# A change to a kernel

A Trainium2 kernel in raw Bass. Each change is traced through the code before it is run; then its result is given, and at the end why.

## The inputs

The reference program's inputs, by name, type and shape:

~~~text
L0_attn_x: float32 [8, 1024, 256]
L0_attn_w_qkva: float32 [768, 256]
L0_attn_gamma: float32 [256]
L0_ffn_router_w: float32 [256, 8]
L0_ffn_w0_kernel: float32 [8, 256, 1368]
L0_ffn_w1_kernel: float32 [8, 256, 1368]
L0_ffn_wo_kernel: float32 [8, 1368, 256]
~~~

## The kernel

This version passes the check below.

~~~python
from contextlib import ExitStack
import numpy as np
import concourse.bass as bass
from concourse import mybir
F32 = mybir.dt.float32
F32R = mybir.dt.float32r
BF16 = mybir.dt.bfloat16
I32 = mybir.dt.int32
ALU = mybir.AluOpType
ACT = mybir.ActivationFunctionType
AXX = mybir.AxisListType.X
P = 128
PREPARE = 6
LN_EPS = 1e-5
NORM_MIN = 1e-12
FREE_SCATTER = 2
FREE_MUL = 2
FREE_DOWN = 3
FREE_ROWS = 2
class Turn:
    def __init__(self, value, least=None):
        self.value = value
        self.fixed = least is None
        self.least = value if least is None else least
    def plus(self, n):
        return Turn(self.value + n, None if self.fixed else self.least + n)
    @property
    def parity(self):
        return self.least % 2
    def count(self, per, more):
        return self.value * per + more
def wait(eng, sem, turn, per, more):
    least = turn.least * per + more
    if turn.fixed and least <= 0:
        return
    assert least > 0
    eng.wait_ge(sem, turn.count(per, more))
class Chain:
    def __init__(self, eng, sem, per):
        self.eng, self.sem, self.per = eng, sem, per
    def begin(self, turn, done=0):
        self.turn, self.n = turn, done
    def link(self, instruction):
        self.n += 1
        instruction.then_inc(self.sem, 1)
        wait(self.eng, self.sem, self.turn, self.per, self.n)
    def end(self):
        assert self.n == self.per, (self.n, self.per)
def build(nc, x_in, w_qkva, gamma_in, router_in, w0_in, w1_in, wo_in, out):
    G, S, D = x_in.shape
    E, _, H = w0_in.shape
    CAP = (2 * S // E + 3) // 4 * 4
    KD = D // P
    TILES = S // P
    HT = TILES // 2
    T = HT * P
    NCH = 3 * D // P
    HC = -(-H // P)
    HLAST = H - (HC - 1) * P
    ROW = D + 4
    GT1, GT2, EX1, TOK = D, D + 1, D + 2, D + 3
    ESLOTS = G * CAP
    NSLOT = E * ESLOTS
    FT = ESLOTS // T
    FJ = T // P
    BATCH = 2
    NTOK = G * S
    WCOL = 2 * KD * P + D
    STAGES = 4
    XSLOTS = 3
    XG = TILES * D
    assert (G, KD, TILES, FT, T, FJ) == (8, 2, 8, 4, 512, 4) and E * 16 <= P
    slots = nc.dram_tensor("slots", [NSLOT + 2 * S, ROW], F32, kind="Internal").ap()
    sums = nc.dram_tensor("sums", [NTOK + T, D], F32, kind="Internal").ap()
    with ExitStack() as ctx:
        def sb(name, shape, dt=F32):
            return ctx.enter_context(nc.sbuf_tensor(name, shape, dt))
        def sem(name):
            return ctx.enter_context(nc.semaphore(name))
        ROWS2 = 2 * FJ * ROW
        xring = sb("xring", [P, 2 * XG + ROWS2])
        assert ROWS2 >= XG
        rows = sb("rows", [P, 2, TILES, ROW])
        xn = sb("xn", [P, HT, D])
        xThi = sb("xThi", [P, 2, KD, T], F32R)
        xTlo = sb("xTlo", [P, 2, KD, T], F32R)
        wThi = sb("wThi", [P, KD, 3 * D], F32R)
        wTlo = sb("wTlo", [P, KD, 3 * D], F32R)
        sig = sb("sig", [P, KD, T])
        y = sb("y", [P, 2, KD, T])
        z = sb("z", [P, 2, KD, T])
        x2nT = sb("x2nT", [P, KD, T])
        fill = sb("fill", [P, FJ, ROW])
        whi = sb("whi", [P, HC, WCOL], F32R)
        wlo = sb("wlo", [P, HC, WCOL], F32R)
        stage = sb("stage", [P, STAGES, WCOL])
        hhi = sb("hhi", [P, 3, T], F32R)
        hlo = sb("hlo", [P, 3, T], F32R)
        ident = sb("ident", [P, P])
        before = sb("before", [P, P], BF16)
        ones = sb("ones", [P, P], BF16)
        router = sb("router", [P, KD, E])
        gamma = sb("gamma", [P, KD])
        halves = sb("halves", [P, 2, 2, HT])
        rank = sb("rank", [P, E])
        dump = sb("dump", [P, 2 * TILES])
        slotbase = sb("slotbase", [P, 1])
        tokid = sb("tokid", [P, TILES])
        expert_no = sb("expert_no", [P, 1])
        st1 = sb("st1", [P, 2, HT, 6])
        mv1 = sb("mv1", [P, 2, HT, 2])
        ve1 = sb("ve1", [P, 2, 2, HT])
        pw1 = sb("pw1", [P, 2, 2, HT])
        nrm = sb("nrm", [P, 2, HT])
        rec = sb("rec", [P, 2, HT])
        sc1 = sb("sc1", [P, 2, HT])
        nb1 = sb("nb1", [P, 2, HT])
        st2 = sb("st2", [P, 2, HT, 6])
        mv2 = sb("mv2", [P, 2, HT, 2])
        ve2 = sb("ve2", [P, 2, HT])
        sc2 = sb("sc2", [P, 2, HT])
        nb2 = sb("nb2", [P, 2, HT])
        mx = sb("mx", [P, TILES])
        dl = sb("dl", [P, TILES, E])
        ex = sb("ex", [P, TILES, E])
        sm = sb("sm", [P, TILES])
        rs = sb("rs", [P, TILES])
        raw = sb("raw", [P, TILES, E])
        eq = sb("eq", [P, TILES, E])
        gate = sb("gate", [P, 2, TILES])
        top = sb("top", [P, 2, TILES])
        mask = sb("mask", [P, 2, TILES, E], BF16)
        cnt1 = sb("cnt1", [P, E])
        pos = sb("pos", [P, 2, TILES, E])
        psel = sb("psel", [P, 2, TILES])
        keep = sb("keep", [P, 2, TILES])
        slotf = sb("slotf", [P, 2, TILES])
        sloti = sb("sloti", [P, 2, 2, TILES], I32)
        gsel = sb("gsel", [P, 2, FJ])
        gslot = sb("gslot", [P, 2, FJ])
        wraw = rows[:, 0].rearrange("p j c -> p (j c)")[:, 0:NCH * D].rearrange("p (c d) -> p c d", c=NCH)
        rows2 = xring[:, 2 * XG:2 * XG + ROWS2].rearrange("p (b j c) -> p b j c", b=2, j=FJ)
        ysb = xring[:, 0:2 * FJ * D].rearrange("p (b j c) -> p b j c", b=2, j=FJ)
        gel = sig
        hf = y[:, 0]
        bank = [ctx.enter_context(nc.psum_tensor(f"bank{i}", [P, 512], F32)) for i in range(8)]
        tA = bank[0:2]
        pa, pkv, pq = bank[2], bank[3], bank[4]
        tC = bank[5:7]
        lg = bank[7][:, 0:TILES * E]
        cum = bank[7][:, 128:128 + 2 * TILES * E]
        tot = bank[7][:, 384:384 + E]
        up = [bank[2:4], bank[5:7]]
        yb = [bank[4], bank[7]]
        x_loaded = [sem(f"x_loaded{h}") for h in range(2)]
        consts_loaded = sem("consts_loaded")
        wq_loaded = sem("wq_loaded")
        consts_made = sem("consts_made")
        fill_made = sem("fill_made")
        fill_id = sem("fill_id")
        prefilled = [sem(f"prefilled{i}") for i in range(2)]
        sums_tail = sem("sums_tail")
        wq_t = sem("wq_t")
        wq_hi = sem("wq_hi")
        wq_lo = sem("wq_lo")
        consts_raw = sem("consts_raw")
        stats_chain1 = sem("stats_chain1")
        fac_chain1 = sem("fac_chain1")
        stats_chain2 = sem("stats_chain2")
        choose_chain = sem("choose_chain")
        place_chain = sem("place_chain")
        gate_chain = sem("gate_chain")
        stats1 = sem("stats1")
        pow1 = sem("pow1")
        fac1 = sem("fac1")
        norm1 = sem("norm1")
        t1 = sem("t1")
        split_hi = sem("split_hi")
        split_lo = sem("split_lo")
        a_done = sem("a_done")
        kv_done = sem("kv_done")
        q_done = sem("q_done")
        sig_done = sem("sig_done")
        scan_done = sem("scan_done")
        z_done = sem("z_done")
        back = sem("back")
        x1_done = sem("x1_done")
        stats2 = sem("stats2")
        pow2 = sem("pow2")
        fac2 = sem("fac2")
        norm2 = sem("norm2")
        x1_stored = [sem(f"x1_stored{h}") for h in range(2)]
        t2 = sem("t2")
        x2nT_done = sem("x2nT_done")
        logits = sem("logits")
        shifted = sem("shifted")
        exps = sem("exps")
        masks = sem("masks")
        counted = sem("counted")
        routed = sem("routed")
        scattered = [sem(f"scattered{h}") for h in range(2)]
        scatter_done = [sem(f"scatter_done{h}") for h in range(2)]
        w_staged = [sem(f"w_staged{i}") for i in range(STAGES)]
        w_hi0 = sem("w_hi0")
        w_split0 = sem("w_split0")
        w_hi = sem("w_hi")
        w_split = sem("w_split")
        rows_loaded = [sem(f"rows_loaded{i}") for i in range(2)]
        ft = sem("ft")
        fx_hi = sem("fx_hi")
        fx_lo = sem("fx_lo")
        gate_done = sem("gate_done")
        up0 = sem("up0")
        up1 = sem("up1")
        gelu_done = sem("gelu_done")
        mul_done = sem("mul_done")
        h_hi = sem("h_hi")
        h_lo = sem("h_lo")
        down = sem("down")
        y_read = sem("y_read")
        added = sem("added")
        rows_free = sem("rows_free")
        apart = {eng: sem(f"apart{i}") for i, eng in enumerate((nc.sync, nc.vector, nc.gpsimd))}
        out_stored = sem("out_stored")
        block = ctx.enter_context(nc.Block())
        def stand_apart(eng):
            eng.sem_inc(apart[eng], 1)
        def xslot(g, h, j, n=1):
            at = (g.value % XSLOTS) * XG + (h * HT + j) * D
            return xring[:, bass.ds(at, n * D)]
        def pipeline(eng, stage_fn):
            for i in range(-2, 2):
                stage_fn(Turn(i))
            with eng.Fori(2, G - 2, 2) as i:
                stage_fn(Turn(i, 2))
                stage_fn(Turn(i + 1, 3))
            for i in range(G - 2, G + 2):
                stage_fn(Turn(i))
        def live(i, ahead):
            return True if not i.fixed else 0 <= i.value + ahead < G
        def experts(eng, fn):
            with eng.Fori(0, E - 1) as e:
                fn(Turn(e, 0), False)
            fn(Turn(E - 1), True)
        def weight_loads(sync, e, hc):
            n = P if hc < HC - 1 else HLAST
            c = slice(hc * P, hc * P + n)
            s = hc % STAGES
            ev = e.value
            for k, w in enumerate((w0_in, w1_in)):
                src = w[bass.ds(ev, 1), :, c].rearrange("o (k p) h -> p (o k) h", p=P)
                dst = stage[:, s, k * KD * P:(k + 1) * KD * P].rearrange("p (k h) -> p k h", k=KD)[:, :, 0:n]
                sync.dma_start(dst, src).then_inc(w_staged[s], 16)
            sync.dma_start(stage[0:n, s, 2 * KD * P:WCOL],
                           wo_in[bass.ds(ev, 1), c, :].rearrange("o h m -> h (o m)")).then_inc(w_staged[s], 16)
        per_stage = [len(range(s, HC, STAGES)) for s in range(STAGES)]
        first_chunks = {-1: range(0, 2), 0: range(2, 6), 1: range(6, HC)}
        def staged(eng, e, hc):
            s = hc % STAGES
            wait(eng, w_staged[s], e, 48 * per_stage[s], 48 * (hc // STAGES + 1))
        def chunk_before(hc):
            return hc - STAGES if hc >= STAGES else max(c for c in range(HC) if c % STAGES == hc) - HC
        @block.sync
        def _(sync):
            def wait_apart(signal, turn, per, more):
                wait(sync, signal, turn, per, more)
                if not turn.fixed:
                    stand_apart(sync)
            def ring_half(g, h):
                at = (g.value % XSLOTS) * XG + h * HT * D
                return xring[:, bass.ds(at, HT * D)].rearrange("p (j c) -> p j c", j=HT)
            def load_x(g, h):
                if not g.fixed or g.value >= XSLOTS:
                    wait_apart(x1_stored[h], g, 16, -16 * (XSLOTS - 1))
                    wait_apart(norm2, g, 2, -2 * XSLOTS + h + 1)
                wait_apart(x_loaded[h], g, 16, 0)
                sync.dma_start(
                    ring_half(g, h),
                    x_in[bass.ds(g.value, 1), h * T:(h + 1) * T, :].rearrange("o (j p) c -> p (o j) c", p=P),
                ).then_inc(x_loaded[h], 16)
            def store_x1(g, h):
                wait_apart(x1_done, g, 2, h + 1)
                wait_apart(x1_stored[h], g, 16, 0)
                sync.dma_start(
                    sums[0:NTOK, :].rearrange("(g t) c -> g t c", g=G)[bass.ds(g.value, 1), h * T:(h + 1) * T, :]
                    .rearrange("o (j p) c -> p (o j) c", p=P),
                    ring_half(g, h),
                ).then_inc(x1_stored[h], 16)
            def first_weights(a, b):
                for hc in range(a, b):
                    sync.wait_ge(w_split0, chunk_before(hc) + 1)
                    weight_loads(sync, Turn(0), hc)
            def empty_slots(a, b):
                for n in range(a, b):
                    if n >= 2:
                        sync.wait_ge(prefilled[n % 2], 16 * BATCH * (n // 2))
                    for m in range(n * BATCH, (n + 1) * BATCH):
                        sync.dma_start(slots[m * T:(m + 1) * T, :].rearrange("(p j) c -> p j c", p=P),
                                       fill[:, :, :]).then_inc(prefilled[n % 2], 16)
            load_x(Turn(0), 0)
            load_x(Turn(0), 1)
            sync.dma_start(gamma[:, :], gamma_in.rearrange("(k p) -> p k", p=P),
                           allow_slow_non_contiguous=True).then_inc(consts_loaded, 16)
            sync.dma_start(router[:, :, :], router_in.rearrange("(k p) e -> p k e", p=P)).then_inc(consts_loaded, 16)
            sync.dma_start(wraw, w_qkva.rearrange("(c p) d -> p c d", p=P)).then_inc(wq_loaded, 16)
            load_x(Turn(1), 0)
            load_x(Turn(1), 1)
            for hc in range(STAGES):
                weight_loads(sync, Turn(0), hc)
            sync.wait_ge(fill_made, 1)
            sync.dma_start(sums[NTOK:NTOK + T, :].rearrange("(p j) c -> p j c", p=P),
                           fill[:, :, 0:D]).then_inc(sums_tail, 16)
            load_x(Turn(2), 0)
            load_x(Turn(2), 1)
            empty_slots(0, 3)
            first_weights(STAGES, STAGES + 2)
            empty_slots(3, 5)
            first_weights(STAGES + 2, 2 * STAGES)
            def step(i):
                for h in range(2):
                    if not i.fixed or i.value < G + 1:
                        store_x1(i.plus(-1), h)
                    if i.fixed and i.value == 1:
                        empty_slots(8 + 2 * h, 10 + 2 * h)
                    if not i.fixed or i.value + 2 < G:
                        load_x(i.plus(2), h)
            empty_slots(5, 8)
            step(Turn(1))
            first_weights(2 * STAGES, HC)
            empty_slots(12, E * FT // BATCH)
            with sync.Fori(2, G - 2) as i:
                step(Turn(i, 2))
            for i in range(G - 2, G + 1):
                step(Turn(i))
            def load_rows(e, t):
                wait_apart(rows_free, e, FT, t + 1)
                for h in range(2):
                    sync.wait_ge(scatter_done[h], 2 * (t + 1) + FREE_SCATTER)
                src = slots[0:NSLOT, :].rearrange("(e s) c -> e s c", e=E)[bass.ds(e.value, 1), t * T:(t + 1) * T, :]
                sync.dma_start(rows2[:, t % 2], src.rearrange("o (p j) c -> p (o j) c", p=P)).then_inc(
                    rows_loaded[t % 2], 16)
            last_there = G - 1 - (G - 1 - 2) % XSLOTS
            for h in range(2):
                sync.wait_ge(x1_stored[h], 16 * (last_there + 1))
            sync.wait_ge(norm2, 2 * (last_there + 1))
            load_rows(Turn(0), 0)
            sync.wait_ge(w_split0, HC)
            def expert(e, last):
                for t in range(FT):
                    if t < FT - 1:
                        load_rows(e, t + 1)
                    elif not last:
                        load_rows(e.plus(1), 0)
                        for hc in range(HC):
                            wait_apart(w_split, e, HC, HC + chunk_before(hc) + 1)
                            weight_loads(sync, e.plus(1), hc)
                    if last:
                        wait_apart(rows_free, e, FT, t + 1 + FREE_ROWS)
                        a, b = t * NTOK // FT, (t + 1) * NTOK // FT
                        sync.dma_start(out.rearrange("g s c -> (g s) c")[a:b, :].rearrange("(p j) c -> p (j c)", p=P),
                                       sums[a:b, :].rearrange("(p j) c -> p (j c)", p=P)).then_inc(out_stored, 16)
            experts(sync, expert)
            sync.wait_ge(out_stored, 16 * FT)
        @block.gpsimd
        def _(pool):
            for h in range(2):
                pool.sem_inc(scatter_done[h], FREE_SCATTER)
            pool.sem_inc(rows_free, FREE_ROWS)
            pool.memset(ident[:, :], 0.0).then_inc(consts_raw, 1)
            pool.memset(before[:, :], 1.0).then_inc(consts_raw, 1)
            pool.wait_ge(consts_raw, 2)
            pool.affine_select(out=ident[:, :], in_=ident[:, :], compare_op=ALU.not_equal, fill=1.0, base=0,
                               pattern=[[-1, P]], channel_multiplier=1)
            pool.affine_select(out=before[:, :], in_=before[:, :], compare_op=ALU.is_gt, fill=0.0, base=0,
                               pattern=[[1, P]], channel_multiplier=-1)
            pool.memset(halves[:, :, 0, :], -0.5)
            pool.memset(halves[:, :, 1, :], 0.5)
            pool.memset(ones[:, :], 1.0)
            pool.memset(fill[:, :, 0:TOK], 0.0)
            pool.iota(fill[:, :, TOK].bitcast(I32), pattern=[[1, FJ]], base=NTOK,
                      channel_multiplier=FJ).then_inc(fill_made, 1)
            pool.iota(rank[:, :], pattern=[[-1, E]], base=E, channel_multiplier=0,
                      allow_small_or_imprecise_dtypes=True)
            pool.iota(dump[:, :], pattern=[[P, 2 * TILES]], base=NSLOT, channel_multiplier=1,
                      allow_small_or_imprecise_dtypes=True)
            pool.iota(tokid[:, :], pattern=[[P, TILES]], base=0, channel_multiplier=1,
                      allow_small_or_imprecise_dtypes=True)
            pool.memset(slotbase[:, :], float(E * ESLOTS))
            pool.memset(expert_no[:, :], 0.0).then_inc(consts_made, 1)
            def first_weights(hc):
                pool.wait_ge(w_hi0, hc + 1)
                pool.tensor_tensor(wlo[:, hc, :], stage[:, hc % STAGES, :], whi[:, hc, :].bitcast(F32),
                                   ALU.subtract).then_inc(w_split0, 1)
            def powers1(g):
                wait(pool, stats1, g, 1, 1)
                flat = [a[:, :, :, :].rearrange("p h k j -> p (h k j)") for a in (pw1, ve1, halves)]
                pool.tensor_tensor(flat[0], flat[1], flat[2], ALU.pow).then_inc(pow1, 1)
            def powers2(g, h):
                wait(pool, stats2, g, 2, h + 1)
                pool.tensor_tensor(sc2[:, h, :], ve2[:, h, :], halves[:, 0, 0, :], ALU.pow).then_inc(pow2, 1)
            def scatter(g, a, b):
                if a == 0:
                    for filled in prefilled:
                        pool.wait_ge(filled, 16 * E * FT // 2)
                    wait(pool, norm2, g, 2, 2)
                    wait(pool, routed, g, 1, 1)
                    stand_apart(pool)
                for t in range(a, b):
                    for k in range(2):
                        pool.indirect_dma_start(slots[:, :],
                                                bass.IndirectOffsetOnAxis(sloti[:, g.parity, k, t:t + 1], 0),
                                                rows[:, g.parity, t, :], None).then_inc(scattered[t // HT], 16)
            def end_scatter(g, h):
                wait(pool, scattered[h], g, 16 * 2 * HT, 16 * 2 * HT)
                pool.sem_inc(scatter_done[h], 1)
            def step(i):
                S, B, Dg = (live(i, n) for n in (2, 0, -2))
                first = first_chunks.get(i.value, ()) if i.fixed else ()
                before_last = i.fixed and i.value == G - 1
                for hc in first[0:len(first) // 2]:
                    first_weights(hc)
                if Dg:
                    scatter(i.plus(-2), 0, HT)
                if S:
                    powers1(i.plus(2))
                if before_last:
                    powers2(i, 0)
                if Dg:
                    scatter(i.plus(-2), HT, HT + 1)
                if B and not before_last:
                    powers2(i, 0)
                if Dg:
                    end_scatter(i.plus(-2), 0)
                    scatter(i.plus(-2), HT + 1, TILES)
                if B:
                    powers2(i, 1)
                for hc in first[len(first) // 2:]:
                    first_weights(hc)
                if Dg:
                    end_scatter(i.plus(-2), 1)
            pipeline(pool, step)
            pool.wait_ge(sums_tail, 16)
            for h in range(2):
                pool.wait_ge(x1_stored[h], 16 * G)
            def expert(e, last):
                for t in range(FT):
                    wait(pool, y_read, e, FT * FJ, FJ * (t + 1) + FJ)
                    stand_apart(pool)
                    for j in range(FJ):
                        idx = rows2[:, t % 2, j, TOK:TOK + 1].bitcast(I32)
                        pool.indirect_dma_start(sums[:, :], bass.IndirectOffsetOnAxis(idx, 0),
                                                ysb[:, t % 2, j, :], None, compute_op=ALU.add).then_inc(added, 16)
                    wait(pool, added, e, 16 * FJ * FT, 16 * FJ * (t + 1))
                    pool.sem_inc(rows_free, 1)
            experts(pool, expert)
        @block.scalar
        def _(act):
            act.sem_inc(y_read, FJ)
            act.wait_ge(consts_loaded, 32)
            def sigmoid(g, h, ch):
                wait(act, a_done, g, 4, 2 * h + ch + 1)
                act.activation(sig[:, ch, :], pa[:, :], ACT.Sigmoid).then_inc(sig_done, 1)
            def normalise1(g, h):
                wait(act, fac1, g, 1, 1)
                wait(act, t1, g, 2, h)
                for j in range(HT):
                    last = act.activation(xn[:, j, :], xslot(g, h, j), ACT.Identity,
                                          bias=nb1[:, h, j:j + 1], scale=sc1[:, h, j:j + 1])
                last.then_inc(norm1, 1)
            def split1(g, h):
                wait(act, t1, g, 2, h + 1)
                for k in range(KD):
                    act.activation(xThi[:, h, k, :], tA[k][:, :], ACT.Copy, scale=gamma[:, k:k + 1]).then_inc(split_hi, 1)
            def normalise2(g, h):
                wait(act, fac2, g, 2, h + 1)
                wait(act, t2, g, 2, h - 1)
                wait(act, scatter_done[h], g, 1, FREE_SCATTER - 1)
                for j in range(HT):
                    last = act.activation(rows[:, g.parity, h * HT + j, 0:D], xslot(g, h, j), ACT.Identity,
                                          bias=nb2[:, h, j:j + 1], scale=sc2[:, h, j:j + 1])
                last.then_inc(norm2, 1)
            def read_t2(g, h):
                wait(act, t2, g, 2, h + 1)
                wait(act, logits, g, 2, h)
                for k in range(KD):
                    act.activation(x2nT[:, k, :], tC[k][:, :], ACT.Copy).then_inc(x2nT_done, 1)
            def exponent(g):
                wait(act, shifted, g, 1, 1)
                act.activation(ex[:, :, :], dl[:, :, :], ACT.Exp).then_inc(exps, 1)
            def projection_weights():
                act.wait_ge(wq_t, 1)
                for k in range(KD):
                    for a, b in ((0, 512), (512, NCH * P)):
                        act.activation(wThi[:, k, a:b], bank[2 + 2 * k + a // 512][:, 0:b - a],
                                       ACT.Copy).then_inc(wq_hi, 1)
            def first_weights(hc):
                staged(act, Turn(0), hc)
                act.activation(whi[:, hc, :], stage[:, hc % STAGES, :], ACT.Copy).then_inc(w_hi0, 1)
            def prepare(e, t):
                for k in range(KD):
                    wait(act, ft, e, KD * FT, KD * t + k + 1)
                    act.activation(xThi[:, t % 2, k, :], tA[k][:, :], ACT.Copy).then_inc(fx_hi, 1)
            def step(i):
                A, B, C, Dg = live(i, 1), live(i, 0), live(i, -1), live(i, -2)
                if i.fixed and i.value == G + 1:
                    prepare(Turn(0), 0)
                first = first_chunks.get(i.value, ()) if i.fixed else ()
                if Dg:
                    exponent(i.plus(-2))
                if B:
                    sigmoid(i, 0, 0)
                if B:
                    sigmoid(i, 0, 1)
                if C:
                    normalise2(i.plus(-1), 0)
                if A:
                    normalise1(i.plus(1), 0)
                if i.fixed and i.value == -1:
                    projection_weights()
                for hc in first[0:len(first) // 2]:
                    first_weights(hc)
                if C:
                    read_t2(i.plus(-1), 0)
                if B:
                    sigmoid(i, 1, 0)
                if A:
                    split1(i.plus(1), 0)
                if C:
                    normalise2(i.plus(-1), 1)
                if B:
                    sigmoid(i, 1, 1)
                if A:
                    normalise1(i.plus(1), 1)
                if C:
                    read_t2(i.plus(-1), 1)
                for hc in first[len(first) // 2:]:
                    first_weights(hc)
                if A:
                    split1(i.plus(1), 1)
            pipeline(act, step)
            for h in range(2):
                act.wait_ge(x1_stored[h], 16 * G)
            def next_weights(e, hc):
                staged(act, e.plus(1), hc)
                wait(act, down, e, HC * FT, HC * (FT - 1) + hc + 1 + FREE_DOWN)
                act.activation(whi[:, hc, :], stage[:, hc % STAGES, :], ACT.Copy).then_inc(w_hi, 1)
            def expert(e, last):
                for t in range(FT):
                    fetch = t == FT - 1 and not last
                    for hc in range(HC):
                        n = P if hc < HC - 1 else HLAST
                        c = HC * t + hc
                        wait(act, up0, e, HC * FT, c + 1)
                        act.activation(gel[0:n, hc % 2, :], up[hc % 2][0][0:n, :],
                                       ACT.Gelu_apprx_tanh).then_inc(gelu_done, 1)
                        wait(act, mul_done, e, HC * FT, c + 1 + FREE_MUL)
                        user = c - 3 if hc >= 3 else c - hc - HC + max(q for q in range(HC) if q % 3 == hc)
                        wait(act, down, e, HC * FT, user + 1 + FREE_DOWN)
                        act.activation(hhi[0:n, hc % 3, :], hf[0:n, hc % 2, :], ACT.Copy).then_inc(h_hi, 1)
                        if hc == PREPARE and (t < FT - 1 or not last):
                            prepare(*(e, t + 1) if t < FT - 1 else (e.plus(1), 0))
                        if fetch and hc >= 3:
                            next_weights(e, hc - 3)
                    if fetch:
                        for hc in range(HC - 3, HC):
                            next_weights(e, hc)
                    wait(act, down, e, HC * FT, HC * (t + 1) + FREE_DOWN)
                    wait(act, gate_done, e, FT, t + 1)
                    wait(act, rows_free, e, FT, t + 1)
                    for j in range(FJ):
                        act.activation(ysb[:, t % 2, j, :], yb[j // 2][:, (j % 2) * D:(j % 2 + 1) * D], ACT.Copy,
                                       scale=gslot[:, t % 2, j:j + 1]).then_inc(y_read, 1)
            experts(act, expert)
        @block.vector
        def _(dve):
            dve.sem_inc(w_split, HC)
            dve.sem_inc(mul_done, FREE_MUL)
            dve.wait_ge(consts_loaded, 32)
            dve.wait_ge(consts_made, 1)
            in_stats1 = Chain(dve, stats_chain1, 4)
            in_fac1 = Chain(dve, fac_chain1, 4)
            in_stats2 = Chain(dve, stats_chain2, 4)
            in_choose = Chain(dve, choose_chain, 14)
            in_place = Chain(dve, place_chain, 9)
            in_gate = Chain(dve, gate_chain, FT + 1)
            def statistics1(g, h):
                wait(dve, x_loaded[h], g, 16, 16)
                stand_apart(dve)
                in_stats1.begin(g, 2 * h)
                for j in range(HT):
                    last = dve.bn_stats(st1[:, h, j, :], xslot(g, h, j))
                in_stats1.link(last)
                stand_apart(dve)
                for j in range(HT):
                    last = dve.bn_aggr(mv1[:, h, j, :], st1[:, h, j, :])
                in_stats1.link(last)
                if h == 1:
                    dve.tensor_scalar(ve1[:, :, 0, :], mv1[:, :, :, 1], LN_EPS, None, ALU.add)
                    dve.tensor_scalar(ve1[:, :, 1, :], mv1[:, :, :, 1], float(D), None, ALU.mult).then_inc(stats1, 1)
            def factors1(g):
                wait(dve, pow1, g, 1, 1)
                in_fac1.begin(g)
                in_fac1.link(dve.tensor_tensor(nrm[:, :, :], pw1[:, :, 0, :], pw1[:, :, 1, :], ALU.mult))
                in_fac1.link(dve.tensor_scalar(rec[:, :, :], nrm[:, :, :], NORM_MIN, None, ALU.max))
                in_fac1.link(dve.reciprocal(rec[:, :, :], rec[:, :, :]))
                in_fac1.link(dve.scalar_tensor_tensor(out=sc1[:, :, :], in0=pw1[:, :, 0, :], scalar=float(D) ** 0.5,
                                                      in1=rec[:, :, :], op0=ALU.mult, op1=ALU.mult))
                dve.scalar_tensor_tensor(out=nb1[:, :, :], in0=mv1[:, :, :, 0], scalar=-1.0, in1=sc1[:, :, :],
                                         op0=ALU.mult, op1=ALU.mult).then_inc(fac1, 1)
                in_fac1.end()
            def split1(g, h):
                for k in range(KD):
                    wait(dve, split_hi, g, 4, 2 * h + k + 1)
                    dve.scalar_tensor_tensor(out=xTlo[:, h, k, :], in0=tA[k][:, :], scalar=gamma[:, k:k + 1],
                                             in1=xThi[:, h, k, :].bitcast(F32), op0=ALU.mult,
                                             op1=ALU.subtract).then_inc(split_lo, 1)
            def recurrence(g, h, ch):
                n = 2 * h + ch + 1
                wait(dve, sig_done, g, 4, n)
                wait(dve, kv_done, g, 4, n)
                dve.tensor_tensor_scan(y[:, h, ch, :], sig[:, ch, :], pkv[:, :],
                                       0.0 if h == 0 else y[:, 0, ch, T - 1:T], ALU.mult, ALU.add).then_inc(scan_done, 1)
                wait(dve, scan_done, g, 4, n)
                wait(dve, q_done, g, 4, n)
                wait(dve, back, g, 2, h - 1)
                dve.tensor_tensor(z[:, h, ch, :], pq[:, :], y[:, h, ch, :], ALU.mult).then_inc(z_done, 1)
            def residual(g, h):
                wait(dve, back, g, 2, h + 1)
                for m in range(HT // 2):
                    at = xslot(g, h, 2 * m, 2)
                    last = dve.tensor_tensor(at, at, tC[m][:, :], ALU.add)
                last.then_inc(x1_done, 1)
            def statistics2(g, h):
                wait(dve, x1_done, g, 2, h + 1)
                stand_apart(dve)
                in_stats2.begin(g, 2 * h)
                for j in range(HT):
                    last = dve.bn_stats(st2[:, h, j, :], xslot(g, h, j))
                in_stats2.link(last)
                stand_apart(dve)
                for j in range(HT):
                    last = dve.bn_aggr(mv2[:, h, j, :], st2[:, h, j, :])
                in_stats2.link(last)
                dve.tensor_scalar(ve2[:, h, :], mv2[:, h, :, 1], LN_EPS, None, ALU.add).then_inc(stats2, 1)
            def factors2(g, h):
                wait(dve, pow2, g, 2, h + 1)
                dve.scalar_tensor_tensor(out=nb2[:, h, :], in0=mv2[:, h, :, 0], scalar=-1.0, in1=sc2[:, h, :],
                                         op0=ALU.mult, op1=ALU.mult).then_inc(fac2, 1)
            def over_experts(ap):
                return ap.unsqueeze(2).to_broadcast([P, TILES, E])
            lg3 = lg.rearrange("p (t e) -> p t e", e=E)
            cum4 = cum.rearrange("p (k t e) -> p k t e", k=2, e=E)
            ranks = rank[:, :].unsqueeze(1).to_broadcast([P, TILES, E])
            def shift(g):
                wait(dve, logits, g, 2, 2)
                in_choose.begin(g)
                in_choose.link(dve.reduce_max(mx[:, :], lg3, AXX))
                dve.tensor_tensor(dl[:, :, :], lg3, over_experts(mx[:, :]), ALU.subtract).then_inc(shifted, 1)
            def softmax(g):
                wait(dve, exps, g, 1, 1)
                link = in_choose.link
                link(dve.reduce_sum(sm[:, :], ex[:, :, :], AXX))
                link(dve.reciprocal(rs[:, :], sm[:, :]))
                link(dve.tensor_tensor(raw[:, :, :], ex[:, :, :], over_experts(rs[:, :]), ALU.mult))
            def choose(g, k):
                link = in_choose.link
                p = raw if k == 0 else ex
                link(dve.reduce_max(gate[:, k, :], p[:, :, :], AXX))
                link(dve.tensor_tensor(eq[:, :, :], p[:, :, :], over_experts(gate[:, k, :]), ALU.is_equal))
                link(dve.tensor_tensor(dl[:, :, :], eq[:, :, :], ranks, ALU.mult))
                link(dve.reduce_max(top[:, k, :], dl[:, :, :], AXX))
                ins = dve.tensor_tensor(mask[:, k, :, :], dl[:, :, :], over_experts(top[:, k, :]), ALU.is_equal)
                if k == 0:
                    link(ins)
                    link(dve.scalar_tensor_tensor(
                        out=ex[:, :, :].rearrange("p t e -> p (t e)"),
                        in0=mask[:, 0, :, :].rearrange("p t e -> p (t e)"), scalar=0.0,
                        in1=raw[:, :, :].rearrange("p t e -> p (t e)"), op0=ALU.is_equal, op1=ALU.mult))
                else:
                    ins.then_inc(masks, 1)
                    in_choose.end()
            def place(g):
                wait(dve, counted, g, 1, 1)
                in_place.begin(g)
                link = in_place.link
                link(dve.tensor_scalar(cnt1[:, :], tot, float(CAP), None, ALU.min))
                dve.tensor_tensor(pos[:, 0, :, :], cum4[:, 0], mask[:, 0, :, :], ALU.mult)
                link(dve.tensor_tensor(pos[:, 1, :, :], cum4[:, 1],
                                       cnt1[:, :].unsqueeze(1).to_broadcast([P, TILES, E]), ALU.add))
                link(dve.tensor_tensor(pos[:, 1, :, :], pos[:, 1, :, :], mask[:, 1, :, :], ALU.mult))
                link(dve.reduce_sum(psel[:, :, :].rearrange("p k t -> p (k t)"),
                                    pos[:, :, :, :].rearrange("p k t e -> p (k t) e"), AXX))
                flat = [a[:, :, :].rearrange("p k t -> p (k t)")
                        for a in (psel, gate, keep, top, slotf, sloti[:, g.parity])]
                psel2, gate2, keep2, top2, slotf2, sloti2 = flat
                row = rows[:, g.parity]
                dve.scalar_tensor_tensor(out=keep2, in0=psel2, scalar=float(CAP), in1=gate2,
                                         op0=ALU.is_lt, op1=ALU.mult)
                link(dve.scalar_tensor_tensor(out=slotf2, in0=top2, scalar=-float(ESLOTS), in1=psel2,
                                              op0=ALU.mult, op1=ALU.add))
                link(dve.scalar_tensor_tensor(out=slotf2, in0=slotf2, scalar=slotbase[:, :], in1=dump[:, :],
                                              op0=ALU.add, op1=ALU.subtract))
                link(dve.scalar_tensor_tensor(out=slotf2, in0=keep2, scalar=0.0, in1=slotf2,
                                              op0=ALU.not_equal, op1=ALU.mult))
                for h in range(2):
                    wait(dve, scatter_done[h], g, 1, FREE_SCATTER - 1)
                dve.tensor_tensor(sloti2, slotf2, dump[:, :], ALU.add)
                dve.tensor_copy(row[:, :, GT1:GT2 + 1], keep[:, :, :].rearrange("p k t -> p t k"))
                dve.tensor_scalar(row[:, :, EX1], top[:, 0, :], -1.0, float(E), ALU.mult, ALU.add)
                dve.tensor_copy(row[:, :, TOK].bitcast(I32), tokid[:, :]).then_inc(routed, 1)
                wait(dve, routed, g, 1, 1)
                link(dve.tensor_scalar(slotbase[:, :], slotbase[:, :], float(CAP), None, ALU.add))
                link(dve.tensor_scalar(tokid[:, :], tokid[:, :], float(S), None, ALU.add))
                in_place.end()
            def projection_weights():
                for k in range(KD):
                    for m, (a, b) in enumerate(((0, 512), (512, NCH * P))):
                        dve.wait_ge(wq_hi, 2 * k + m + 1)
                        dve.tensor_tensor(wTlo[:, k, a:b], bank[2 + 2 * k + m][:, 0:b - a],
                                          wThi[:, k, a:b].bitcast(F32), ALU.subtract).then_inc(wq_lo, 1)
            def prepare(e, t):
                p = t % 2
                wait(dve, rows_loaded[p], e, 16 * FT // 2, 16 * (t // 2 + 1))
                dve.scalar_tensor_tensor(out=gsel[:, 0, :], in0=rows2[:, p, :, EX1], scalar=expert_no[:, :],
                                         in1=rows2[:, p, :, GT1], op0=ALU.is_equal, op1=ALU.mult)
                in_gate.begin(e, t)
                in_gate.link(dve.scalar_tensor_tensor(out=gsel[:, 1, :], in0=rows2[:, p, :, EX1],
                                                      scalar=expert_no[:, :], in1=rows2[:, p, :, GT2],
                                                      op0=ALU.not_equal, op1=ALU.mult))
                dve.tensor_tensor(gslot[:, p, :], gsel[:, 0, :], gsel[:, 1, :], ALU.add).then_inc(gate_done, 1)
                for k in range(KD):
                    wait(dve, fx_hi, e, KD * FT, KD * t + k + 1)
                    dve.tensor_tensor(xTlo[:, p, k, :], tA[k][:, :], xThi[:, p, k, :].bitcast(F32),
                                      ALU.subtract).then_inc(fx_lo, 1)
            def step(i):
                S, A, B, C, Dg = (live(i, n) for n in (2, 1, 0, -1, -2))
                if i.fixed and i.value == G + 1:
                    prepare(Turn(0), 0)
                if Dg:
                    shift(i.plus(-2))
                if C:
                    residual(i.plus(-1), 0)
                if B:
                    split1(i, 1)
                    recurrence(i, 0, 0)
                if C:
                    statistics2(i.plus(-1), 0)
                if Dg:
                    softmax(i.plus(-2))
                if A:
                    factors1(i.plus(1))
                if C:
                    factors2(i.plus(-1), 0)
                if B:
                    recurrence(i, 0, 1)
                if C:
                    residual(i.plus(-1), 1)
                if Dg:
                    choose(i.plus(-2), 0)
                    choose(i.plus(-2), 1)
                if C:
                    statistics2(i.plus(-1), 1)
                if B:
                    recurrence(i, 1, 0)
                if C:
                    factors2(i.plus(-1), 1)
                if A:
                    if i.fixed and i.value == -1:
                        projection_weights()
                    split1(i.plus(1), 0)
                if Dg:
                    place(i.plus(-2))
                if S:
                    statistics1(i.plus(2), 0)
                if B:
                    recurrence(i, 1, 1)
                if S:
                    statistics1(i.plus(2), 1)
            pipeline(dve, step)
            def next_weights(e, hc):
                wait(dve, w_hi, e, HC, hc + 1)
                dve.tensor_tensor(wlo[:, hc, :], stage[:, hc % STAGES, :], whi[:, hc, :].bitcast(F32),
                                  ALU.subtract).then_inc(w_split, 1)
            def expert(e, last):
                for t in range(FT):
                    fetch = t == FT - 1 and not last
                    for hc in range(HC):
                        n = P if hc < HC - 1 else HLAST
                        c = HC * t + hc
                        wait(dve, gelu_done, e, HC * FT, c + 1)
                        wait(dve, up1, e, HC * FT, c + 1)
                        dve.tensor_tensor(hf[0:n, hc % 2, :], up[hc % 2][1][0:n, :], gel[0:n, hc % 2, :],
                                          ALU.mult).then_inc(mul_done, 1)
                        wait(dve, h_hi, e, HC * FT, c + 1)
                        dve.tensor_tensor(hlo[0:n, hc % 3, :], hf[0:n, hc % 2, :], hhi[0:n, hc % 3, :].bitcast(F32),
                                          ALU.subtract).then_inc(h_lo, 1)
                        if hc == PREPARE and t < FT - 1:
                            prepare(e, t + 1)
                        elif hc == PREPARE and not last:
                            in_gate.begin(e, FT)
                            in_gate.link(dve.tensor_scalar(expert_no[:, :], expert_no[:, :], 1.0, None, ALU.add))
                            prepare(e.plus(1), 0)
                        if fetch and hc >= 3:
                            next_weights(e, hc - 3)
                    if fetch:
                        for hc in range(HC - 3, HC):
                            next_weights(e, hc)
            experts(dve, expert)
        @block.tensor
        def _(pe):
            pe.sem_inc(down, FREE_DOWN)
            pe.wait_ge(consts_made, 1)
            pe.wait_ge(consts_loaded, 32)
            PARTS = ((0, 0), (0, 1), (1, 0))
            def projection(g, h, ch):
                n = 2 * h + ch
                if ch == 0:
                    wait(pe, split_lo, g, 4, 2 * h + 2)
                for dst, which, free, done in ((pa, 2, sig_done, a_done), (pkv, 1, scan_done, kv_done),
                                               (pq, 0, z_done, q_done)):
                    wait(pe, free, g, 4, n)
                    cols = slice((which * KD + ch) * P, (which * KD + ch + 1) * P)
                    for m, (wp, xp) in enumerate(PARTS):
                        for k in range(KD):
                            last = pe.matmul(dst[:, :], (wThi, wTlo)[wp][:, k, cols], (xThi, xTlo)[xp][:, h, k, :],
                                             start=m == 0 and k == 0, stop=m == 2 and k == KD - 1)
                    last.then_inc(done, 1)
            def transpose1(g, h):
                wait(pe, norm1, g, 2, h + 1)
                wait(pe, split_lo, g, 4, 2 * h)
                for j in range(HT):
                    for k in range(KD):
                        last = pe.transpose(tA[k][:, j * P:(j + 1) * P], xn[:, j, k * P:(k + 1) * P], ident[:, :])
                last.then_inc(t1, 1)
            def transpose_back(g, h):
                wait(pe, z_done, g, 4, 2 * h + 2)
                if h == 0:
                    wait(pe, x2nT_done, g, 4, 0)
                else:
                    wait(pe, x1_done, g, 2, 1)
                for j in range(HT):
                    for k in range(KD):
                        at = (j % 2) * D + k * P
                        last = pe.transpose(tC[j // 2][:, at:at + P], z[:, h, k, j * P:(j + 1) * P], ident[:, :])
                last.then_inc(back, 1)
            def transpose2(g, h):
                wait(pe, norm2, g, 2, h + 1)
                if h == 0:
                    wait(pe, x1_done, g, 2, 2)
                else:
                    wait(pe, x2nT_done, g, 4, 2)
                for j in range(HT):
                    for k in range(KD):
                        last = pe.transpose(tC[k][:, j * P:(j + 1) * P], rows[:, g.parity, h * HT + j, k * P:(k + 1) * P], ident[:, :])
                last.then_inc(t2, 1)
            def route(g, h):
                wait(pe, x2nT_done, g, 4, 2 * h + 2)
                wait(pe, shifted if h == 0 else routed, g, 1, 0)
                for j in range(HT):
                    for k in range(KD):
                        at = (h * HT + j) * E
                        last = pe.matmul(lg[:, at:at + E], x2nT[:, k, j * P:(j + 1) * P], router[:, k, :],
                                         start=k == 0, stop=k == KD - 1)
                last.then_inc(logits, 1)
            def count(g):
                wait(pe, masks, g, 1, 1)
                cum4 = cum.rearrange("p (k t e) -> p k t e", k=2, e=E)
                for t in range(TILES):
                    pe.matmul(cum4[:, :, t, :], before[:, :], mask[:, :, t, :], start=True, stop=t == 0)
                    for u in range(t):
                        pe.matmul(cum4[:, :, t, :], ones[:, :], mask[:, :, u, :], start=False, stop=u == t - 1)
                for t in range(TILES):
                    last = pe.matmul(tot, ones[:, :], mask[:, 0, t, :], start=t == 0, stop=t == TILES - 1)
                last.then_inc(counted, 1)
            pe.wait_ge(wq_loaded, 16)
            for k in range(KD):
                for c in range(NCH):
                    last = pe.transpose(bank[2 + 2 * k + c // 4][:, (c % 4) * P:(c % 4 + 1) * P],
                                        wraw[:, c, k * P:(k + 1) * P], ident[:, :])
            last.then_inc(wq_t, 1)
            def prepare(e, t):
                p = t % 2
                wait(pe, rows_loaded[p], e, 16 * FT // 2, 16 * (t // 2 + 1))
                for k in range(KD):
                    for j in range(FJ):
                        last = pe.transpose(tA[k][:, j * P:(j + 1) * P], rows2[:, p, j, k * P:(k + 1) * P], ident[:, :])
                    last.then_inc(ft, 1)
            def step(i):
                A, B, C, Dg = live(i, 1), live(i, 0), live(i, -1), live(i, -2)
                if i.fixed and i.value == G + 1:
                    prepare(Turn(0), 0)
                if i.fixed and i.value == 0:
                    pe.wait_ge(wq_lo, 2 * KD)
                if C:
                    transpose_back(i.plus(-1), 0)
                if B:
                    projection(i, 0, 0)
                if C:
                    transpose_back(i.plus(-1), 1)
                if B:
                    projection(i, 0, 1)
                if B:
                    projection(i, 1, 0)
                if C:
                    transpose2(i.plus(-1), 0)
                if A:
                    transpose1(i.plus(1), 0)
                if C:
                    route(i.plus(-1), 0)
                if Dg:
                    count(i.plus(-2))
                if B:
                    projection(i, 1, 1)
                if C:
                    transpose2(i.plus(-1), 1)
                if A:
                    transpose1(i.plus(1), 1)
                if C:
                    route(i.plus(-1), 1)
            pipeline(pe, step)
            pe.wait_ge(w_split0, HC)
            pe.wait_ge(z_done, 4 * G)
            pe.wait_ge(x2nT_done, 4 * G)
            def up_chunk(e, t, hc):
                n = P if hc < HC - 1 else HLAST
                c = HC * t + hc
                if t == 0:
                    wait(pe, w_split, e, HC, hc + 1)
                if hc == 0:
                    wait(pe, fx_lo, e, KD * FT, KD * (t + 1))
                user = c - 2 if hc >= 2 else c - hc - HC + max(q for q in range(HC) if q % 2 == hc)
                wait(pe, mul_done, e, HC * FT, user + 1 + FREE_MUL)
                for w, done in ((0, up0), (1, up1)):
                    for m, (wp, xp) in enumerate(PARTS):
                        for k in range(KD):
                            at = (w * KD + k) * P
                            last = pe.matmul(up[hc % 2][w][0:n, :], (whi, wlo)[wp][:, hc, at:at + n],
                                             (xThi, xTlo)[xp][:, t % 2, k, :],
                                             start=m == 0 and k == 0, stop=m == 2 and k == KD - 1)
                    last.then_inc(done, 1)
            def down_chunk(e, t, hc):
                n = P if hc < HC - 1 else HLAST
                wait(pe, h_lo, e, HC * FT, HC * t + hc + 1)
                if hc == 0:
                    wait(pe, y_read, e, FT * FJ, FJ * t + FJ)
                    pe.wait_ge(routed, G)
                for j in range(FJ):
                    for m, (wp, xp) in enumerate(PARTS):
                        last = pe.matmul(yb[j // 2][:, (j % 2) * D:(j % 2 + 1) * D],
                                         (hhi, hlo)[xp][0:n, hc % 3, j * P:(j + 1) * P],
                                         (whi, wlo)[wp][0:n, hc, 2 * KD * P:WCOL],
                                         start=hc == 0 and m == 0 and j % 2 == 0,
                                         stop=hc == HC - 1 and m == 2, skip_group_check=True)
                last.then_inc(down, 1)
            def expert(e, last):
                for t in range(FT):
                    for hc in range(HC):
                        up_chunk(e, t, hc)
                        if hc == PREPARE and (t < FT - 1 or not last):
                            prepare(*(e, t + 1) if t < FT - 1 else (e.plus(1), 0))
                        if hc >= 2:
                            down_chunk(e, t, hc - 2)
                    for hc in range(HC - 2, HC):
                        down_chunk(e, t, hc)
            experts(pe, expert)
    return nc
_INS = ["L0_attn_x", "L0_attn_w_qkva", "L0_attn_gamma", "L0_ffn_router_w", "L0_ffn_w0_kernel", "L0_ffn_w1_kernel",
        "L0_ffn_wo_kernel"]
def kernel(**inputs):
    import numpy as _np
    import concourse.bacc as _bacc
    from concourse import mybir as _mybir
    from concourse.bass_utils import run_bass_kernel_spmd as _run
    nc = _bacc.Bacc("TRN2", target_bir_lowering=False, num_devices=1)
    arrays, args = {}, []
    for name in _INS:
        a = _np.ascontiguousarray(inputs[name])
        arrays[f"in_{name}"] = a
        args.append(nc.dram_tensor(f"in_{name}", a.shape, _mybir.dt.from_np(a.dtype), kind="ExternalInput").ap())
    out = nc.dram_tensor("out_0", arrays["in_L0_attn_x"].shape, F32, kind="ExternalOutput").ap()
    build(nc, *args, out)
    r = _run(nc, [arrays], core_ids=[0])
    return r.results[0]["out_0"]
~~~

## The check

Each version is built for the chip and then run in the instruction-level simulator with its race detector on. The run must end, and the outputs must be finite and agree with the reference within bounds. A version can fail by a data race, a semaphore race, a deadlock, NaN or inf, wrong values, a read of memory that it has not written, or a refusal by the build. The simulator fills memory that was never written with NaN and refuses most reads of bytes that still belong to an earlier tile.

## Change 1, to the kernel above

~~~diff
--- before.py
+++ after.py
@@ -736,12 +736,13 @@
                 S, A, B, C, Dg = (live(i, n) for n in (2, 1, 0, -1, -2))
                 if i.fixed and i.value == G + 1:
                     prepare(Turn(0), 0)
+                if C:
+                    residual(i.plus(-1), 0)
+                if B:
+                    split1(i, 1)
                 if Dg:
                     shift(i.plus(-2))
-                if C:
-                    residual(i.plus(-1), 0)
-                if B:
-                    split1(i, 1)
+                if B:
                     recurrence(i, 0, 0)
                 if C:
                     statistics2(i.plus(-1), 0)
@@ -855,7 +856,12 @@
                 last.then_inc(t2, 1)
             def route(g, h):
                 wait(pe, x2nT_done, g, 4, 2 * h + 2)
-                wait(pe, shifted if h == 0 else routed, g, 1, 0)
+                if h == 0:
+                    wait(pe, shifted, g, 1, 0)
+                elif live(g, 1):
+                    wait(pe, z_done, g, 4, 8)
+                else:
+                    wait(pe, routed, g, 1, 0)
                 for j in range(HT):
                     for k in range(KD):
                         at = (h * HT + j) * E
@@ -893,6 +899,8 @@
                     pe.wait_ge(wq_lo, 2 * KD)
                 if C:
                     transpose_back(i.plus(-1), 0)
+                if Dg:
+                    route(i.plus(-2), 1)
                 if B:
                     projection(i, 0, 0)
                 if C:
@@ -915,8 +923,6 @@
                     transpose2(i.plus(-1), 1)
                 if A:
                     transpose1(i.plus(1), 1)
-                if C:
-                    route(i.plus(-1), 1)
             pipeline(pe, step)
             pe.wait_ge(w_split0, HC)
             pe.wait_ge(z_done, 4 * G)
~~~

### Trace

1. Hunks in order.
   - DVE `step`: `shift(i-2)` moves from before `residual(i-1,0)` to after `split1(i,1)`. `recurrence(i,0,0)` keeps its own `if B`. Touched: lg (bank 7), mx, dl, `logits`, `shifted`.
   - `route`: for h=1 the wait `routed >= g` becomes `z_done >= 4g+8` while `live(g,1)`. Otherwise it stays `routed >= g`.
   - PE `step`: `route(i-2,1)` is added after `transpose_back(i-1,0)`.
   - PE `step`: `route(i-1,1)` at the end is removed. So route(g,1) moves from step g+1 to step g+2.

2. Are all eight calls still made? `Dg` is live(i,-2). Steps 2..5 run in the loop with g=0..3, fixed steps 6..9 give g=4..7, and `range(G - 2, G + 2)` reaches 9. Each g gets one call. In the loop, `i.plus(-2)` has least 0 or 1, so the z_done least is 8 or 12 and x2nT_done's is 4 or 8; `assert least > 0` holds. For an unfixed turn `live` returns True.

3. Bank 7 on the PE side: what reads it while route(g,1) writes lg? The previous reader is place(g-1) (tot, cum), in DVE step g+1. The DVE order there is `place(i.plus(-2))`, `statistics1`, `recurrence(i, 1, 1)`. That recurrence raises z_done to 4(g+1)+4 = 4g+8. Issue order alone is not completion, but place contains `wait(dve, routed, g, 1, 1)`, and its tot and cum reads are ahead of that: the tot read and the cum4[:,1] read are linked, while the cum4[:,0] read feeds a linked reduce and precedes the routed increment. With g=3: place(2) is finished before z_done reaches 20, the value route(3,1) waits for. The wait therefore covers the old one.

4. The tail: g=6 gives live(6,1) true and z_done >= 32, reached by recurrence(7,1,1) in step 7, before PE step 8. For g=7, live is false and `routed >= 7` comes from place(6) in DVE step 8; the route runs in PE step 9. Both values are reachable.

5. lg half 0 against the readers: route(g,0) in step g+1 waits `shifted >= g`, that is shift(g-1), now in the same step on DVE after residual and split1. shift(g-1) waits `logits >= 2g`, met by route(g-1,1), which PE issues earlier in that step. For g=3, PE step 4 runs route(2,1), then route(3,0) after shifted=3, then count(2). place(2) reads only after counted=3, and PE leaves bank 7 alone until route(3,1) passes step 3's wait. No two engines meet in the bank.

6. Do the flags lose a partial sum? Each group of two matmuls closes before the next starts. The Trainium skill's PSUM page says `first_mm` clears bits of the bank and not data, so route(g,1)'s starts leave half 0's finished logits in place. count(g-1) still falls between route(g,0) and route(g,1), with its groups closed.

7. x2nT lives longer now. It is written by read_t2(g,1) in ACT step g+1, and the next writer is read_t2(g+1,0) in step g+2. That one has `wait(act, logits, g, 2, h)`, here 2(g+1), the increment of route(g,1). The overwrite is ordered. The read is preceded by x2nT_done >= 4g+4.

8. Deadlock at a middle step i=4.
   - PE: transpose_back(3,0) needs z_done 14 and x2nT_done 12, both from step 3. route(2,1) needs x2nT_done 12 and z_done 16, again step 3 work.
   - DVE: residual(3,0) needs back 7, just issued. split1(4,1) needs split_hi 20, ACT's last work of step 3. shift(2) then needs logits 6.
   - ACT: exponent(2) needs shifted 3, then sigmoid(4,0,0), which recurrence(4,0,0) needs; shift comes ahead of that recurrence.
   - read_t2(3,0) needs logits 6, already given.
   
   In step 3, recurrence(3,1,1) sits behind statistics1(5,0), whose load needs x1_stored and norm2 for group 2. Those come from residual and normalise2 of the same step, not from route(2,1). No cycle.

9. Ends. Step 2 is the first with route(0,1): z_done >= 8 from recurrence(1,1,1) in step 1, where PE had projection(1,1,1). Step 9: PE, ACT and DVE start with prepare(0,0). Its load waits for x1_stored 96, norm2 12 and scatter_done 4, and needs nothing from route(7,1). Then route(7,1) raises logits to 16, shift(7) follows, then exponent, choose and count(7).

10. Did the removed routed wait guard anything else on PE? mask is reused only after place's `counted` wait; rows by normalise2 is guarded by t2 and scatter_done. The down matmuls into bank 7 have their own `pe.wait_ge(routed, G)`. For dl, shift(g) rewrites it after softmax(g-1) had waited for exps; the relative order of those is unchanged.

11. Weighing: no operand, shape or allocation changes. The riskiest new access is route(g,1) writing bank 7 after place(g-1)'s reads without the routed wait; `wait(pe, z_done, g, 4, 8)` with place's own routed wait closes it. The forecast is a pass.

Verdict before the run: it passes the check (chance of passing: 95 in 100).

### Result

The version passed the check.

## Why change 1 passed

A near version deadlocked:

~~~text
DeadlockException: Deadlock detected!
simulate(): machine quiescent with 46 timeline(s) still parked — deadlock:
  core 0 I-118: parked on SemWait { wait: SyncWait { sync_type: semaphore, id: 134, ant_name: Some("x1_done"), wait_mode: sem_ge_imm, wait_value: Some(1), wait_reg: None }, receive_overhead_ns: 0 }
  core 0 I-1201: parked on SemWait { wait: SyncWait { sync_type: semaphore, id: 127, ant_name: Some("a_done"), wait_mode: sem_ge_imm, wait_value: Some(3), wait_reg: None }, receive_overhead_ns: 8 }
[cut]
~~~

From that version to this one:

~~~diff
--- before.py
+++ after.py
@@ -743,4 +743,5 @@
                 if Dg:
                     shift(i.plus(-2))
+                if B:
                     recurrence(i, 0, 0)
                 if C:
~~~

The most fragile spot is the split of the DVE block. `shift` belongs to `Dg` and `recurrence(i, 0, 0)` to `B`, and the separate `if B:` keeps them apart. In steps 0 and 1, B holds and Dg does not.

The near version lacks that line, so `recurrence(0, 0, 0)` is never issued. Likely chain: `recurrence(0, 0, 1)` waits for kv_done 2. The PE may write `pkv` for that chunk only after scan_done 1, which the skipped scan would have given. `pa` comes before `pkv` and frees on sig_done, so a_done reaches 2 and stops.

ACT's `sigmoid(0, 1, 0)` then waits for a_done 3, as I-1201 shows. No residual follows, so `store_x1` of group 0 waits for x1_done 1, as I-118 shows. The PE and DVE waits are not among the printed lines. The rule comes from the code: each count assumes one call per group, half and chunk.

The new wait in `route` also holds. z_done 4g+8 comes from `recurrence(g+1, 1, 1)`, which DVE issues after `place(g-1)` and that function's own `wait(dve, routed, g, 1, 1)`. The reads of bank 7 are therefore over. For g = 7 no such recurrence exists, and `routed` 7 is used.

The trace in hindsight. The forecast was right. Steps 3 and 4 decided the semaphore exchange: 20 for route(3,1), 32 for route(6,1), routed 7 for route(7,1) all recount. Step 8 closed the middle trip. The fault that the near version had was covered only by step 1's "keeps its own `if B`"; step 2 counted the calls of `route` but no step counted those of `recurrence` in steps 0 and 1, where B and Dg differ. The pass settles that the printed version ends without a deadlock or a reported race in the simulator; a run on the chip is not run.

To carry over. When a call is moved between guarded blocks of a software pipeline, recount the calls of every statement left beside it in the first and last steps, where the guards differ. When one semaphore replaces another, check that its last increment follows the old readers.
